# Feeding the transposed activations by block DMA and a VectorE transpose, regrouping row pairs, and moving the final add onto VectorE

A Trainium2 kernel in raw Bass, reviewed for correctness before it was run.

## The reference

~~~python
import numpy as np
import jax
import jax.numpy as jnp
def _softmax(x, axis=-1):
    return jax.nn.softmax(x, axis=axis)
def _gelu(x):
    return jax.nn.gelu(x, approximate=True)
def _silu(x):
    return jax.nn.silu(x)
def _sigmoid(x):
    return jax.nn.sigmoid(x)
def _layernorm(x, axis=-1, eps=1e-5):
    m = jnp.mean(x, axis=axis, keepdims=True)
    v = jnp.var(x, axis=axis, keepdims=True)
    return (x - m) / jnp.sqrt(v + eps)
def _scatter_add(tgt, idx, src, axis=0):
    return tgt.at[idx].add(src)
def _segment_sum(src, seg, n):
    return jax.ops.segment_sum(src, seg, n)
kernel_name = 'mk_conv_seq_d1_conv_nhwc64_d2a6d4'
def setup_inputs(seed: int = 0):
    np.random.seed(seed)
    _w = jnp.asarray
    def _rec_inputs():
        import jax
        import jax.numpy as jnp
        _gk = jax.random.key(seed)
        x = -7.109e-05 + 0.9999 * jax.random.normal(jax.random.fold_in(_gk, 1), (64, 128, 128, 64), jnp.float32)
        return x
    x = _rec_inputs()
    def _L0_conv_setup():
        import jax, jax.numpy as jnp
        import numpy as np
        B, H, W, C = (64, 128, 128, 64)
        BN_EPS = 0.001
        key = jax.random.key(seed)
        ks = jax.random.split(key, 12)
        u = lambda k, shape: jax.random.uniform(k, shape, jnp.float32, -0.05, 0.05)
        return {'x': jax.random.normal(ks[0], (B, H, W, C), jnp.float32), 'gamma': jnp.ones((C,), jnp.float32), 'beta': jnp.zeros((C,), jnp.float32), 'moving_mean': jax.random.normal(ks[1], (C,), jnp.float32) * 0.1, 'moving_var': jnp.ones((C,), jnp.float32) + jax.random.uniform(ks[2], (C,), jnp.float32) * 0.1, 'Wq': u(ks[3], (C, C)), 'bq': jnp.zeros((C,), jnp.float32), 'Wk': u(ks[4], (C, C)), 'bk': jnp.zeros((C,), jnp.float32), 'Wv': u(ks[5], (C, C)), 'bv': jnp.zeros((C,), jnp.float32), 'Wo': u(ks[6], (C, C)), 'bo': jnp.zeros((C,), jnp.float32)}
    _L0_conv_all = _L0_conv_setup()
    _L0_conv_in = {k: v for k, v in _L0_conv_all.items() if k in ('gamma', 'beta', 'moving_mean', 'moving_var', 'Wq', 'bq', 'Wk', 'bk', 'Wv', 'bv', 'Wo', 'bo', )}
    del _L0_conv_all
    return {
        "x": x,
        "L0_conv_gamma": _L0_conv_in["gamma"],
        "L0_conv_beta": _L0_conv_in["beta"],
        "L0_conv_moving_mean": _L0_conv_in["moving_mean"],
        "L0_conv_moving_var": _L0_conv_in["moving_var"],
        "L0_conv_Wq": _L0_conv_in["Wq"],
        "L0_conv_bq": _L0_conv_in["bq"],
        "L0_conv_Wk": _L0_conv_in["Wk"],
        "L0_conv_bk": _L0_conv_in["bk"],
        "L0_conv_Wv": _L0_conv_in["Wv"],
        "L0_conv_bv": _L0_conv_in["bv"],
        "L0_conv_Wo": _L0_conv_in["Wo"],
        "L0_conv_bo": _L0_conv_in["bo"],
    }
def reference(x, L0_conv_gamma, L0_conv_beta, L0_conv_moving_mean, L0_conv_moving_var, L0_conv_Wq, L0_conv_bq, L0_conv_Wk, L0_conv_bk, L0_conv_Wv, L0_conv_bv, L0_conv_Wo, L0_conv_bo):
    import jax
    import jax.numpy as jnp
    def _L0_conv_ref(x, gamma, beta, moving_mean, moving_var, Wq, bq, Wk, bk, Wv, bv, Wo, bo):
        import jax, jax.numpy as jnp
        import numpy as np
        B, H, W, C = (64, 128, 128, 64)
        BN_EPS = 0.001
        xn = (x - moving_mean) * jax.lax.rsqrt(moving_var + BN_EPS) * gamma + beta
        q = xn @ Wq + bq
        k = xn @ Wk + bk
        v = xn @ Wv + bv
        d = k.shape[-1]
        scores = jnp.einsum('bhid,bhjd->bhij', q, k) * d ** (-0.5)
        attn = jax.nn.softmax(scores, axis=-1)
        out = jnp.einsum('bhij,bhjd->bhid', attn, v)
        out = out @ Wo + bo
        return xn + out
    def _gn(v, G=32, eps=1e-5):
        B_, H_, W_, C_ = v.shape
        g = v.reshape(B_, H_, W_, G, C_ // G)
        m = jnp.mean(g, axis=(1, 2, 4), keepdims=True)
        s = jnp.var(g, axis=(1, 2, 4), keepdims=True)
        return ((g - m) / jnp.sqrt(s + eps)).reshape(v.shape)
    def _ln_c(v, eps=1e-6):
        m = jnp.mean(v, axis=-1, keepdims=True)
        s = jnp.var(v, axis=-1, keepdims=True)
        return (v - m) / jnp.sqrt(s + eps)
    def _ln_t(v, eps=1e-5):
        m = jnp.mean(v, axis=-1, keepdims=True)
        s = jnp.var(v, axis=-1, keepdims=True)
        return (v - m) / jnp.sqrt(s + eps)
    def _to_tokens(v):
        B_, H_, W_, C_ = v.shape
        return v.reshape(B_, H_ * W_, C_)
    def _from_tokens(t, like):
        return t.reshape(like.shape)
    x = _L0_conv_ref(x, L0_conv_gamma, L0_conv_beta, L0_conv_moving_mean, L0_conv_moving_var, L0_conv_Wq, L0_conv_bq, L0_conv_Wk, L0_conv_bk, L0_conv_Wv, L0_conv_bv, L0_conv_Wo, L0_conv_bo)
    return x
_drawn_inputs = setup_inputs
def setup_inputs(seed=0):
    import zlib
    import numpy as np
    out = dict(_drawn_inputs(seed))
    spreads = {'L0_conv_gamma': (1.0, 0.2),
     'L0_conv_beta': (0.0, 0.1),
     'L0_conv_bq': (0.0, 0.8),
     'L0_conv_bk': (0.0, 0.8),
     'L0_conv_bv': (0.0, 0.348),
     'L0_conv_bo': (0.0, 0.1)}
    factors = {'L0_conv_moving_var': 4.037, 'L0_conv_Wq': 8.0, 'L0_conv_Wk': 8.0, 'L0_conv_Wv': 7.619}
    for name, (base, spread) in spreads.items():
        noise = np.random.default_rng([zlib.crc32(name.encode()), seed]).standard_normal(out[name].shape)
        drawn = base * np.exp(spread * noise) if base else spread * noise
        out[name] = jnp.asarray(drawn.astype(out[name].dtype))
    for name, factor in factors.items():
        out[name] = (out[name] * factor).astype(out[name].dtype)
    return out
~~~

## The kernel before

This version passed the check below.

~~~python
from contextlib import ExitStack
import concourse.bass as bass
from concourse import mybir
F32 = mybir.dt.float32
ALU = mybir.AluOpType
ACT = mybir.ActivationFunctionType
AX_X = mybir.AxisListType.X
BN_EPS = 0.001
GROUP = 8
BODY = 8
SEMS = 4
DMA_INC = 16
def build(nc: bass.Bass, x, gamma, beta, mean, var, wq, bq, wk, bk, wv, bv, wo, bo, out):
    B, H, W, C = x.shape
    PAIRS = GROUP // 2
    HALF = GROUP // 2
    N = B * H // GROUP
    SCALE = float(C) ** -0.5
    assert W == 128 and 2 * C == 128 and N % BODY == 0 and N >= 4 * BODY
    x_groups = x.rearrange("b h w c -> (b h) w c").rearrange("(g s) w c -> g w s c", s=GROUP)
    out_groups = out.rearrange("b h w c -> (b h) w c").rearrange("(g s) w c -> g w s c", s=GROUP)
    with ExitStack() as ctx:
        def sb(name, shape, dtype=F32):
            return ctx.enter_context(nc.sbuf_tensor(name, shape, dtype))
        def psum(name, shape=(128, 512)):
            return ctx.enter_context(nc.psum_tensor(name, list(shape), F32))
        def sem(name):
            return ctx.enter_context(nc.semaphore(name))
        def sem_ring(name, size=SEMS):
            return [sem(f"{name}{i}") for i in range(size)]
        x_in = sb("x_in", [128, 8, GROUP, C])
        xT = sb("xT", [128, 4, PAIRS, W])
        g = sb("g", [128, 4, PAIRS, W])
        x_weighted = sb("x_weighted", [128, 2, GROUP, 2, C])
        x_scaled_rows = sb("x_scaled_rows", [128, 8, GROUP, C])
        row_const = sb("row_const", [128, 4, GROUP])
        row_max = sb("row_max", [128, 4, GROUP])
        top = sb("top", [128, 4, GROUP])
        neg_top = sb("neg_top", [128, 4, GROUP])
        probs = sb("probs", [128, 2, GROUP, W])
        prob_sum = sb("prob_sum", [128, 4, GROUP])
        probsT = sb("probsT", [128, 2, GROUP, W])
        uT = sb("uT", [128, 2, PAIRS, W])
        inv_sum = sb("inv_sum", [128, 4, GROUP])
        attn = sb("attn", [128, 4, GROUP, C])
        y = sb("y", [128, 4, GROUP, C])
        ident = sb("ident", [128, 128])
        w_g = sb("w_g", [128, 2, C])
        w_o = sb("w_o", [128, 2, C])
        g_bias = sb("g_bias", [128, 1])
        const_bias = sb("const_bias", [128, 1])
        row_weights = sb("row_weights", [128, 2, C])
        out_bias = sb("out_bias", [128, C])
        w_raw = sb("w_raw", [C, 4, C])
        w_fold = sb("w_fold", [C, 3, C])
        w_foldT = sb("w_foldT", [C, 3, 2, C])
        norm_col = sb("norm_col", [C, 4])
        norm_row = sb("norm_row", [128, 5, C])
        bias_col = sb("bias_col", [C, 3])
        bias_fold = sb("bias_fold", [C, 3])
        bias_wide = sb("bias_wide", [C, 3, 128])
        ab_col = sb("ab_col", [C, 2])
        b_row = sb("b_row", [128, C])
        col_tmp = sb("col_tmp", [C, 3])
        row_tmp = sb("row_tmp", [128, 3, C])
        ux_ps, g_ps, probsT_ps, o_ps = (psum(n) for n in ("ux_ps", "g_ps", "probsT_ps", "o_ps"))
        score_ps = [psum(f"score_ps{i}", (128, 2, 512)) for i in range(2)]
        x_loaded = sem_ring("x_loaded", 8)
        y_stored = sem_ring("y_stored")
        xT_made = sem_ring("xT_made")
        g_made = sem_ring("g_made")
        scores_made = sem_ring("scores_made")
        probsT_a_made = sem_ring("probsT_a_made")
        probsT_b_made = sem_ring("probsT_b_made")
        u_made = sem_ring("u_made")
        o_made = sem_ring("o_made")
        xT_kept = sem_ring("xT_kept")
        g_kept = sem_ring("g_kept")
        u_kept = sem_ring("u_kept")
        max_found = sem_ring("max_found")
        top_found = sem_ring("top_found")
        neg_top_found = sem_ring("neg_top_found")
        const_found = sem_ring("const_found")
        probs_a_found = sem_ring("probs_a_found")
        probs_b_found = sem_ring("probs_b_found")
        probsT_a_kept = sem_ring("probsT_a_kept")
        probsT_b_kept = sem_ring("probsT_b_kept")
        sum_inverted = sem_ring("sum_inverted")
        attn_kept = sem_ring("attn_kept")
        x_weighed = sem_ring("x_weighed")
        x_scaled = sem_ring("x_scaled")
        y_found = sem_ring("y_found")
        params_loaded = sem("params_loaded")
        pool_const = sem("pool_const")
        dve_setup = sem("dve_setup")
        pe_setup = sem("pe_setup")
        act_setup = sem("act_setup")
        COL_VAR, ROW_VAR, FOLDED, TRANSPOSED, BIASED, WIDE, DVE_READY = 1, 2, 23, 24, 25, 26, 34
        PARAM_DMAS = 4 + 4 + 5 + 3
        POOL_CONSTS = 3
        class Turn:
            def __init__(self, eng, r, dma):
                self.r = r
                self.uses = {k: eng.snap(r * 2 + k) for k in range(-2, 5)}
                self.dma = {k: eng.snap((r * 2 + k) * DMA_INC) for k in range(-2, 5)} if dma else {}
                self.dma8 = {k: eng.snap((r + k) * DMA_INC) for k in range(0, 3)} if dma else {}
        def uses(r, n):
            k = n // SEMS + 1
            return 2 * r + k if isinstance(r, int) else r.uses[k]
        def dma_uses(r, n):
            k = n // SEMS + 1
            return DMA_INC * (2 * r + k) if isinstance(r, int) else r.dma[k]
        def load_uses(r, n):
            k = n // 8 + 1
            return DMA_INC * (r + k) if isinstance(r, int) else r.dma8[k]
        def group(r, n):
            return (r if isinstance(r, int) else r.r) * BODY + n
        def parts(n):
            return n % SEMS
        block = ctx.enter_context(nc.Block())
        def pipeline(eng, step, dma=False):
            for t in range(-3, 2 * BODY):
                step(0, t, True)
            with eng.Fori(2, N // BODY - 1) as r:
                turn = Turn(eng, r, dma)
                for t in range(BODY):
                    step(turn, t, False)
            for t in range(BODY + 4):
                step(N // BODY - 1, t, True)
        def exists(r, n, peeled):
            return not peeled or 0 <= group(r, n) < N
        @block.sync
        def _(sp):
            for i, w in enumerate((wq, wk, wv, wo)):
                sp.dma_start(w_raw[:, i, :], w).then_inc(params_loaded, DMA_INC)
            for i, v in enumerate((gamma, beta, mean, var)):
                sp.dma_start(norm_col[:, i:i + 1], v.rearrange("(c o) -> c o", o=1)).then_inc(params_loaded, DMA_INC)
            for i, v in enumerate((gamma, beta, mean, var, bo)):
                sp.dma_start(norm_row[:, i, :], v.rearrange("(o c) -> o c", o=1).broadcast_to([128, C])).then_inc(params_loaded, DMA_INC)
            for i, v in enumerate((bq, bk, bv)):
                sp.dma_start(bias_col[:, i:i + 1], v.rearrange("(c o) -> c o", o=1)).then_inc(params_loaded, DMA_INC)
            def load(r, n, peeled):
                if not exists(r, n, peeled):
                    return
                if exists(r, n - 8, peeled):
                    sp.wait_ge(u_made[parts(n)], uses(r, n - 8))
                    sp.wait_ge(x_weighed[parts(n)], uses(r, n - 8))
                sp.dma_start(x_in[:, n % 8, :, :], x_groups[group(r, n)]).then_inc(x_loaded[n % 8], DMA_INC)
            def store(r, n, peeled):
                if not exists(r, n, peeled):
                    return
                sp.wait_ge(y_found[parts(n)], uses(r, n))
                sp.dma_start(out_groups[group(r, n)], y[:, parts(n), :, :]).then_inc(y_stored[parts(n)], DMA_INC)
            load(0, 0, True)
            def step(r, t, peeled):
                load(r, t + 4, peeled)
                store(r, t - 3, peeled)
            for t in range(-3, 2 * BODY):
                step(0, t, True)
            with sp.Fori(2, N // BODY - 2) as r:
                turn = Turn(sp, r, False)
                for t in range(BODY):
                    step(turn, t, False)
            for t in range(BODY):
                step(N // BODY - 2, t, True)
            for t in range(BODY + 3):
                step(N // BODY - 1, t, True)
            for s in y_stored:
                sp.wait_ge(s, DMA_INC * (N // SEMS))
        @block.gpsimd
        def _(pool):
            nc.gpsimd.memset(ident[:], 0.0).then_inc(pool_const, 1)
            nc.gpsimd.memset(w_g[:], 0.0).then_inc(pool_const, 1)
            nc.gpsimd.memset(w_o[:], 0.0).then_inc(pool_const, 1)
            pool.wait_ge(pool_const, POOL_CONSTS)
            nc.gpsimd.affine_select(out=ident[:], in_=ident[:], compare_op=ALU.not_equal, fill=1.0, base=0,
                                    pattern=[[-1, 128]], channel_multiplier=1).then_inc(pool_const, 1)
            weights_b = row_weights[:, None, :, :].broadcast_to([128, GROUP, 2, C])
            bias_b = out_bias[:, None, :].broadcast_to([128, GROUP, C])
            pool.wait_ge(dve_setup, DVE_READY)
            def step(r, t, peeled):
                n = t + 2
                if exists(r, n, peeled):
                    s = parts(n)
                    pool.wait_ge(x_loaded[n % 8], load_uses(r, n))
                    if exists(r, n - 2, peeled):
                        pool.wait_ge(const_found[parts(n - 2)], uses(r, n - 2))
                        pool.wait_ge(x_scaled[parts(n - 2)], uses(r, n - 2))
                    nc.gpsimd.tensor_tensor(x_weighted[:, n % 2], x_in[:, n % 8, :, None, :].broadcast_to([128, GROUP, 2, C]),
                                            weights_b, ALU.mult).then_inc(x_weighed[s], 1)
                    pool.wait_ge(x_weighed[s], uses(r, n))
                    if exists(r, n - 8, peeled):
                        pool.wait_ge(y_found[s], uses(r, n - 8))
                    nc.gpsimd.tensor_tensor(x_scaled_rows[:, n % 8], x_weighted[:, n % 2, :, 0, :], bias_b,
                                            ALU.add).then_inc(x_scaled[s], 1)
                n = t - 3
                if exists(r, n, peeled):
                    s = parts(n)
                    pool.wait_ge(attn_kept[s], uses(r, n))
                    pool.wait_ge(x_scaled[s], uses(r, n))
                    if exists(r, n - 4, peeled):
                        pool.wait_ge(y_stored[s], dma_uses(r, n - 4))
                    nc.gpsimd.tensor_tensor(y[:, s], attn[:, s], x_scaled_rows[:, n % 8], ALU.add).then_inc(y_found[s], 1)
            pipeline(pool, step, dma=True)
        @block.scalar
        def _(act):
            act.wait_ge(dve_setup, ROW_VAR)
            nc.scalar.activation(col_tmp[:, 1:2], col_tmp[:, 0:1], ACT.Sqrt).then_inc(act_setup, 1)
            nc.scalar.activation(row_tmp[:, 1, :], row_tmp[:, 0, :], ACT.Sqrt).then_inc(act_setup, 1)
            probsT_rows = probsT_ps[:].rearrange("p (s w) -> p s w", s=HALF)
            def step(r, t, peeled):
                n = t - 1
                if exists(r, n, peeled):
                    s = parts(n)
                    act.wait_ge(probsT_a_made[s], uses(r, n))
                    if exists(r, n - 2, peeled):
                        act.wait_ge(u_made[parts(n - 2)], uses(r, n - 2))
                    nc.scalar.activation(probsT[:, n % 2, 0:HALF, :], probsT_rows, ACT.Copy).then_inc(probsT_a_kept[s], 1)
                n = t + 1
                if exists(r, n, peeled):
                    s = parts(n)
                    act.wait_ge(g_made[s], uses(r, n))
                    if exists(r, n - 4, peeled):
                        act.wait_ge(scores_made[s], uses(r, n - 4))
                    nc.scalar.activation(g[:, s].rearrange("p k w -> p (k w)"), g_ps[:],
                                         ACT.Identity, bias=g_bias[:, 0:1]).then_inc(g_kept[s], 1)
                n = t - 1
                if exists(r, n, peeled):
                    s = parts(n)
                    act.wait_ge(probsT_b_made[s], uses(r, n))
                    nc.scalar.activation(probsT[:, n % 2, HALF:GROUP, :], probsT_rows, ACT.Copy).then_inc(probsT_b_kept[s], 1)
                n = t
                if exists(r, n, peeled):
                    s = parts(n)
                    act.wait_ge(neg_top_found[s], uses(r, n))
                    if exists(r, n - 2, peeled):
                        act.wait_ge(probsT_b_made[parts(n - 2)], uses(r, n - 2))
                    if exists(r, n - 4, peeled):
                        act.wait_ge(sum_inverted[s], uses(r, n - 4))
                    for q in range(GROUP):
                        last = nc.scalar.activation(probs[:, n % 2, q, :], score_ps[n % 2][:, q % 2, q // 2 * W:(q // 2 + 1) * W],
                                                    ACT.Exp, bias=neg_top[:, s, q:q + 1], accum_out=prob_sum[:, s, q:q + 1])
                        if q == HALF - 1:
                            last.then_inc(probs_a_found[s], 1)
                    last.then_inc(probs_b_found[s], 1)
            act.wait_ge(dve_setup, DVE_READY)
            pipeline(act, step)
        @block.vector
        def _(dve):
            done = [0]
            def chain(ins):
                done[0] += 1
                ins.then_inc(dve_setup, 1)
                dve.wait_ge(dve_setup, done[0])
            dve.wait_ge(params_loaded, DMA_INC * PARAM_DMAS)
            chain(nc.vector.tensor_scalar(col_tmp[:, 0:1], norm_col[:, 3:4], BN_EPS, None, ALU.add))
            chain(nc.vector.tensor_scalar(row_tmp[:, 0, :], norm_row[:, 3, :], BN_EPS, None, ALU.add))
            assert done[0] == ROW_VAR
            dve.wait_ge(act_setup, 2)
            def refine(root, v, tmp):
                chain(nc.vector.tensor_tensor(tmp, root, root, ALU.mult))
                chain(nc.vector.tensor_tensor(tmp, tmp, v, ALU.mult))
                chain(nc.vector.tensor_scalar(tmp, tmp, -0.5, 1.5, ALU.mult, ALU.add))
                chain(nc.vector.tensor_tensor(root, root, tmp, ALU.mult))
            a_row = row_weights[:, 0, :]
            chain(nc.vector.reciprocal(col_tmp[:, 2:3], col_tmp[:, 1:2]))
            refine(col_tmp[:, 2:3], col_tmp[:, 0:1], col_tmp[:, 1:2])
            chain(nc.vector.tensor_tensor(ab_col[:, 0:1], col_tmp[:, 2:3], norm_col[:, 0:1], ALU.mult))
            chain(nc.vector.tensor_tensor(ab_col[:, 1:2], ab_col[:, 0:1], norm_col[:, 2:3], ALU.mult))
            chain(nc.vector.tensor_tensor(ab_col[:, 1:2], norm_col[:, 1:2], ab_col[:, 1:2], ALU.subtract))
            chain(nc.vector.reciprocal(row_tmp[:, 2, :], row_tmp[:, 1, :]))
            refine(row_tmp[:, 2, :], row_tmp[:, 0, :], row_tmp[:, 1, :])
            chain(nc.vector.tensor_tensor(a_row, row_tmp[:, 2, :], norm_row[:, 0, :], ALU.mult))
            chain(nc.vector.tensor_tensor(b_row[:], a_row, norm_row[:, 2, :], ALU.mult))
            chain(nc.vector.tensor_tensor(b_row[:], norm_row[:, 1, :], b_row[:], ALU.subtract))
            chain(nc.vector.tensor_tensor(b_row[:], b_row[:], norm_row[:, 4, :], ALU.add))
            chain(nc.vector.tensor_scalar(w_fold[:, 0, :], w_raw[:, 0, :], ab_col[:, 0:1], SCALE, ALU.mult, ALU.mult))
            chain(nc.vector.tensor_scalar(w_fold[:, 1, :], w_raw[:, 1, :], ab_col[:, 0:1], None, ALU.mult))
            chain(nc.vector.tensor_scalar(w_fold[:, 2, :], w_raw[:, 2, :], ab_col[:, 0:1], None, ALU.mult))
            dve.wait_ge(pe_setup, 1)
            chain(nc.vector.tensor_tensor(bias_fold[:], o_ps[0:C, 0:3], bias_col[:], ALU.add))
            assert done[0] == FOLDED
            dve.wait_ge(pe_setup, 2)
            chain(nc.vector.tensor_copy(w_foldT[:], g_ps[0:C, 0:3 * 2 * C].rearrange("p (k h c) -> p k h c", k=3, h=2)))
            assert done[0] == TRANSPOSED
            chain(nc.vector.tensor_scalar(bias_fold[:, 0:1], bias_fold[:, 0:1], SCALE, None, ALU.mult))
            assert done[0] == BIASED
            chain(nc.vector.tensor_copy(bias_wide[:], bias_fold[:, :, None].broadcast_to([C, 3, 128])))
            assert done[0] == WIDE
            dve.wait_ge(pe_setup, 3)
            dve.wait_ge(pool_const, POOL_CONSTS + 1)
            for h in range(2):
                p = slice(h * C, (h + 1) * C)
                chain(nc.vector.tensor_copy(w_g[p, h, :], ux_ps[p, 0:C]))
                chain(nc.vector.tensor_copy(w_o[p, h, :], ux_ps[p, C:2 * C]))
            chain(nc.vector.tensor_copy(row_weights[:, 1, :], ux_ps[:, 2 * C:3 * C]))
            chain(nc.vector.tensor_tensor(out_bias[:], ux_ps[:, 3 * C:4 * C], b_row[:], ALU.add))
            chain(nc.vector.tensor_copy(g_bias[:], ux_ps[:, 4 * C:4 * C + 1]))
            chain(nc.vector.tensor_copy(const_bias[:], ux_ps[:, 4 * C + 1:4 * C + 2]))
            assert done[0] == DVE_READY, done[0]
            o_rows = o_ps[:].rearrange("p (s c) -> p s c", s=GROUP)
            def step(r, t, peeled):
                n = t - 3
                if exists(r, n, peeled):
                    s = parts(n)
                    dve.wait_ge(probs_b_found[s], uses(r, n))
                    nc.vector.reciprocal(inv_sum[:, s, :], prob_sum[:, s, :]).then_inc(sum_inverted[s], 1)
                    dve.wait_ge(sum_inverted[s], uses(r, n))
                    dve.wait_ge(o_made[s], uses(r, n))
                    if exists(r, n - 4, peeled):
                        dve.wait_ge(y_found[s], uses(r, n - 4))
                    nc.vector.tensor_tensor(attn[:, s], o_rows, inv_sum[:, s, :, None].broadcast_to([128, GROUP, C]),
                                            ALU.mult).then_inc(attn_kept[s], 1)
                n = t
                if exists(r, n, peeled):
                    s = parts(n)
                    dve.wait_ge(scores_made[s], uses(r, n))
                    nc.vector.tensor_reduce(row_max[:, s, :].rearrange("p (k h) -> p h k", h=2),
                                            score_ps[n % 2][:].rearrange("p h (k w) -> p h k w", k=PAIRS),
                                            AX_X, ALU.max).then_inc(max_found[s], 1)
                n = t - 2
                if exists(r, n, peeled):
                    s = parts(n)
                    dve.wait_ge(u_made[s], uses(r, n))
                    if exists(r, n - 2, peeled):
                        dve.wait_ge(o_made[parts(n - 2)], uses(r, n - 2))
                    nc.vector.tensor_copy(uT[:, n % 2], ux_ps[:].rearrange("p (k w) -> p k w", k=PAIRS)) \
                        .then_inc(u_kept[s], 1)
                n = t
                if exists(r, n, peeled):
                    s = parts(n)
                    dve.wait_ge(max_found[s], uses(r, n))
                    dve.wait_ge(const_found[s], uses(r, n))
                    nc.vector.scalar_tensor_tensor(top[:, s, :], row_const[:, s, :], const_bias[:, 0:1], row_max[:, s, :],
                                                   ALU.add, ALU.add).then_inc(top_found[s], 1)
                    dve.wait_ge(top_found[s], uses(r, n))
                    nc.vector.scalar_tensor_tensor(neg_top[:, s, :], row_const[:, s, :], const_bias[:, 0:1], top[:, s, :],
                                                   ALU.add, ALU.subtract).then_inc(neg_top_found[s], 1)
                n = t + 1
                if exists(r, n, peeled):
                    s = parts(n)
                    dve.wait_ge(x_weighed[s], uses(r, n))
                    nc.vector.tensor_reduce(row_const[:, s, :], x_weighted[:, n % 2, :, 1, :],
                                            AX_X, ALU.add).then_inc(const_found[s], 1)
                n = t + 2
                if exists(r, n, peeled):
                    s = parts(n)
                    dve.wait_ge(xT_made[s], uses(r, n))
                    if exists(r, n - 4, peeled):
                        dve.wait_ge(scores_made[s], uses(r, n - 4))
                    nc.vector.tensor_copy(xT[:, s], ux_ps[:].rearrange("p (k w) -> p k w", k=PAIRS)) \
                        .then_inc(xT_kept[s], 1)
            pipeline(dve, step)
        @block.tensor
        def _(pe):
            pe.wait_ge(dve_setup, FOLDED - 1)
            for i in range(3):
                last = nc.tensor.matmul(o_ps[0:C, i:i + 1], w_raw[:, i, :], ab_col[:, 1:2], start=True, stop=True)
            last.then_inc(pe_setup, 1)
            pe.wait_ge(pool_const, POOL_CONSTS + 1)
            for i in range(3):
                for h in range(2):
                    last = nc.tensor.transpose(g_ps[0:C, (2 * i + h) * C:(2 * i + h + 1) * C], w_fold[:, i, :],
                                               ident[0:C, 0:C])
            last.then_inc(pe_setup, 1)
            pe.wait_ge(dve_setup, WIDE)
            wqT, wkT, wvT = (w_foldT[:, i].rearrange("p h c -> p (h c)") for i in range(3))
            for o, lhsT, rhs in ((0, wqT, w_foldT[:, 1, 0, :]),
                                 (C, wvT, w_raw[:, 3, :]),
                                 (2 * C, bias_wide[:, 1, :], w_foldT[:, 0, 0, :]),
                                 (3 * C, bias_wide[:, 2, :], w_raw[:, 3, :]),
                                 (4 * C, wkT, bias_fold[:, 0:1]),
                                 (4 * C + 1, bias_wide[:, 0, :], bias_fold[:, 1:2])):
                last = nc.tensor.matmul(ux_ps[:, o:o + rhs.shape[1]], lhsT, rhs, start=True, stop=True)
            last.then_inc(pe_setup, 1)
            pe.wait_ge(dve_setup, DVE_READY)
            w_g_all = w_g[:].rearrange("p h c -> p (h c)")
            w_o_all = w_o[:].rearrange("p h c -> p (h c)")
            def transposed_probs(n, first):
                for q in range(first, first + HALF):
                    last = nc.tensor.transpose(probsT_ps[:, (q - first) * W:(q - first + 1) * W], probs[:, n % 2, q, :], ident[:])
                return last
            def step(r, t, peeled):
                n = t
                if exists(r, n, peeled):
                    s = parts(n)
                    pe.wait_ge(g_kept[s], uses(r, n))
                    if exists(r, n - 2, peeled):
                        pe.wait_ge(probs_b_found[parts(n - 2)], uses(r, n - 2))
                    for k in range(PAIRS):
                        for h in range(2):
                            half = slice(h * C, (h + 1) * C)
                            last = nc.tensor.matmul(score_ps[n % 2][:, h, k * W:(k + 1) * W], g[half, s, k, :],
                                                    xT[half, s, k, :], start=True, stop=True)
                    last.then_inc(scores_made[s], 1)
                n = t - 2
                if exists(r, n, peeled):
                    s = parts(n)
                    pe.wait_ge(probsT_b_kept[s], uses(r, n))
                    if exists(r, n + 3, peeled):
                        pe.wait_ge(xT_kept[parts(n + 3)], uses(r, n + 3))
                    for k in range(PAIRS):
                        for h in range(2):
                            last = nc.tensor.matmul(ux_ps[h * C:(h + 1) * C, k * W:(k + 1) * W], x_in[:, n % 8, 2 * k + h, :],
                                                    probsT[:, n % 2, 2 * k + h, :], start=True, stop=True)
                    last.then_inc(u_made[s], 1)
                n = t - 1
                if exists(r, n, peeled):
                    s = parts(n)
                    pe.wait_ge(probs_a_found[s], uses(r, n))
                    if exists(r, n - 1, peeled):
                        pe.wait_ge(probsT_b_kept[parts(n - 1)], uses(r, n - 1))
                    transposed_probs(n, 0).then_inc(probsT_a_made[s], 1)
                n = t + 1
                if exists(r, n, peeled):
                    s = parts(n)
                    pe.wait_ge(xT_kept[s], uses(r, n))
                    if exists(r, n - 1, peeled):
                        pe.wait_ge(g_kept[parts(n - 1)], uses(r, n - 1))
                    nc.tensor.matmul(g_ps[:], w_g_all, xT[:, s].rearrange("p k w -> p (k w)"),
                                     start=True, stop=True).then_inc(g_made[s], 1)
                n = t - 1
                if exists(r, n, peeled):
                    s = parts(n)
                    pe.wait_ge(probs_b_found[s], uses(r, n))
                    pe.wait_ge(probsT_a_kept[s], uses(r, n))
                    transposed_probs(n, HALF).then_inc(probsT_b_made[s], 1)
                n = t + 2
                if exists(r, n, peeled):
                    s = parts(n)
                    pe.wait_ge(x_loaded[n % 8], load_uses(r, n))
                    if exists(r, n - 4, peeled):
                        pe.wait_ge(u_kept[parts(n - 4)], uses(r, n - 4))
                    for k in range(PAIRS):
                        last = nc.tensor.transpose(ux_ps[:, k * W:(k + 1) * W],
                                                   x_in[:, n % 8, 2 * k:2 * k + 2, :].rearrange("p s c -> p (s c)"), ident[:])
                    last.then_inc(xT_made[s], 1)
                n = t - 2
                if exists(r, n, peeled):
                    s = parts(n)
                    pe.wait_ge(u_kept[s], uses(r, n))
                    if exists(r, n - 1, peeled):
                        pe.wait_ge(attn_kept[parts(n - 1)], uses(r, n - 1))
                    for k in range(PAIRS):
                        last = nc.tensor.matmul(o_ps[:, k * 2 * C:(k + 1) * 2 * C], uT[:, n % 2, k, :], w_o_all,
                                                start=True, stop=True)
                    last.then_inc(o_made[s], 1)
            pipeline(pe, step, dma=True)
_PARAMS = ["gamma", "beta", "moving_mean", "moving_var", "Wq", "bq", "Wk", "bk", "Wv", "bv", "Wo", "bo"]
def kernel(**inputs):
    import numpy as np
    import concourse.bacc as bacc
    from concourse.bass_utils import run_bass_kernel_spmd
    nc = bacc.Bacc("TRN2", target_bir_lowering=False, num_devices=1)
    arrays, aps = {}, []
    for name in ["x"] + ["L0_conv_" + p for p in _PARAMS]:
        a = np.ascontiguousarray(inputs[name])
        arrays[f"in_{name}"] = a
        aps.append(nc.dram_tensor(f"in_{name}", a.shape, mybir.dt.from_np(a.dtype), kind="ExternalInput").ap())
    aps.append(nc.dram_tensor("out_0", inputs["x"].shape, F32, kind="ExternalOutput").ap())
    build(nc, *aps)
    r = run_bass_kernel_spmd(nc, [arrays], core_ids=[0])
    return r.results[0]["out_0"]
~~~

## The change

The change takes the transpose of x off TensorE. Four 32-partition DMAs per group place x in `x_quads`, so that one VectorE 32×32 block transpose yields `xT`, and after setup `u_ps` becomes a bank used only for the attention product. Rows are paired as (k, k+4) instead of (2k, 2k+1). The final scale-and-add becomes eight fused VectorE instructions writing `y`, and the row maximum and row constant share `row_stat` so that two small reductions give the exponent bias. The first output matmul is issued ahead of the second half of the probability transposes.

~~~diff
--- before.py
+++ after.py
@@ -17,8 +17,9 @@
     N = B * H // GROUP
     SCALE = float(C) ** -0.5
     assert W == 128 and 2 * C == 128 and N % BODY == 0 and N >= 4 * BODY
     x_groups = x.rearrange("b h w c -> (b h) w c").rearrange("(g s) w c -> g w s c", s=GROUP)
+    x_blocks = x.rearrange("b h w c -> (b h) w c").rearrange("(g h k) (b t) (a c) -> g h a t (k b) c", h=2, k=GROUP // 2, t=32, c=32)
     out_groups = out.rearrange("b h w c -> (b h) w c").rearrange("(g s) w c -> g w s c", s=GROUP)
     with ExitStack() as ctx:
         def sb(name, shape, dtype=F32):
             return ctx.enter_context(nc.sbuf_tensor(name, shape, dtype))
@@ -28,28 +29,26 @@
             return ctx.enter_context(nc.semaphore(name))
         def sem_ring(name, size=SEMS):
             return [sem(f"{name}{i}") for i in range(size)]
         x_in = sb("x_in", [128, 8, GROUP, C])
+        x_quads = sb("x_quads", [128, 4, PAIRS, W])
         xT = sb("xT", [128, 4, PAIRS, W])
         g = sb("g", [128, 4, PAIRS, W])
-        x_weighted = sb("x_weighted", [128, 2, GROUP, 2, C])
+        x_weighted = sb("x_weighted", [128, 2, GROUP, 2 * C + 1])
         x_scaled_rows = sb("x_scaled_rows", [128, 8, GROUP, C])
-        row_const = sb("row_const", [128, 4, GROUP])
-        row_max = sb("row_max", [128, 4, GROUP])
-        top = sb("top", [128, 4, GROUP])
+        row_stat = sb("row_stat", [128, 4, GROUP, 3])
         neg_top = sb("neg_top", [128, 4, GROUP])
         probs = sb("probs", [128, 2, GROUP, W])
         prob_sum = sb("prob_sum", [128, 4, GROUP])
         probsT = sb("probsT", [128, 2, GROUP, W])
         uT = sb("uT", [128, 2, PAIRS, W])
         inv_sum = sb("inv_sum", [128, 4, GROUP])
-        attn = sb("attn", [128, 4, GROUP, C])
         y = sb("y", [128, 4, GROUP, C])
+        ROW_MAX, ROW_CONST, NEG_SUM = 0, 1, 2
         ident = sb("ident", [128, 128])
         w_g = sb("w_g", [128, 2, C])
         w_o = sb("w_o", [128, 2, C])
         g_bias = sb("g_bias", [128, 1])
-        const_bias = sb("const_bias", [128, 1])
         row_weights = sb("row_weights", [128, 2, C])
         out_bias = sb("out_bias", [128, C])
         w_raw = sb("w_raw", [C, 4, C])
         w_fold = sb("w_fold", [C, 3, C])
@@ -62,13 +61,13 @@
         ab_col = sb("ab_col", [C, 2])
         b_row = sb("b_row", [128, C])
         col_tmp = sb("col_tmp", [C, 3])
         row_tmp = sb("row_tmp", [128, 3, C])
-        ux_ps, g_ps, probsT_ps, o_ps = (psum(n) for n in ("ux_ps", "g_ps", "probsT_ps", "o_ps"))
+        u_ps, g_ps, probsT_ps, o_ps = (psum(n) for n in ("u_ps", "g_ps", "probsT_ps", "o_ps"))
         score_ps = [psum(f"score_ps{i}", (128, 2, 512)) for i in range(2)]
         x_loaded = sem_ring("x_loaded", 8)
+        quads_loaded = sem_ring("quads_loaded")
         y_stored = sem_ring("y_stored")
-        xT_made = sem_ring("xT_made")
         g_made = sem_ring("g_made")
         scores_made = sem_ring("scores_made")
         probsT_a_made = sem_ring("probsT_a_made")
         probsT_b_made = sem_ring("probsT_b_made")
@@ -85,9 +84,8 @@
         probs_b_found = sem_ring("probs_b_found")
         probsT_a_kept = sem_ring("probsT_a_kept")
         probsT_b_kept = sem_ring("probsT_b_kept")
         sum_inverted = sem_ring("sum_inverted")
-        attn_kept = sem_ring("attn_kept")
         x_weighed = sem_ring("x_weighed")
         x_scaled = sem_ring("x_scaled")
         y_found = sem_ring("y_found")
         params_loaded = sem("params_loaded")
@@ -102,15 +100,19 @@
             def __init__(self, eng, r, dma):
                 self.r = r
                 self.uses = {k: eng.snap(r * 2 + k) for k in range(-2, 5)}
                 self.dma = {k: eng.snap((r * 2 + k) * DMA_INC) for k in range(-2, 5)} if dma else {}
+                self.quads = {k: eng.snap((r * 2 + k) * 4 * DMA_INC) for k in range(-2, 5)} if dma else {}
                 self.dma8 = {k: eng.snap((r + k) * DMA_INC) for k in range(0, 3)} if dma else {}
         def uses(r, n):
             k = n // SEMS + 1
             return 2 * r + k if isinstance(r, int) else r.uses[k]
         def dma_uses(r, n):
             k = n // SEMS + 1
             return DMA_INC * (2 * r + k) if isinstance(r, int) else r.dma[k]
+        def quad_uses(r, n):
+            k = n // SEMS + 1
+            return 4 * DMA_INC * (2 * r + k) if isinstance(r, int) else r.quads[k]
         def load_uses(r, n):
             k = n // 8 + 1
             return DMA_INC * (r + k) if isinstance(r, int) else r.dma8[k]
         def group(r, n):
@@ -145,15 +147,28 @@
                 if exists(r, n - 8, peeled):
                     sp.wait_ge(u_made[parts(n)], uses(r, n - 8))
                     sp.wait_ge(x_weighed[parts(n)], uses(r, n - 8))
                 sp.dma_start(x_in[:, n % 8, :, :], x_groups[group(r, n)]).then_inc(x_loaded[n % 8], DMA_INC)
+            def load_quads(r, n, peeled):
+                if not exists(r, n, peeled):
+                    return
+                s = parts(n)
+                if exists(r, n - 4, peeled):
+                    sp.wait_ge(xT_kept[s], uses(r, n - 4))
+                for h in range(2):
+                    for a in range(2):
+                        q = 32 * (2 * h + a)
+                        sp.dma_start(x_quads[q:q + 32, s].rearrange("p k (b c) -> p (k b) c", c=32),
+                                     x_blocks[group(r, n), h, a]).then_inc(quads_loaded[s], DMA_INC)
             def store(r, n, peeled):
                 if not exists(r, n, peeled):
                     return
                 sp.wait_ge(y_found[parts(n)], uses(r, n))
                 sp.dma_start(out_groups[group(r, n)], y[:, parts(n), :, :]).then_inc(y_stored[parts(n)], DMA_INC)
+            load_quads(0, 0, True)
             load(0, 0, True)
             def step(r, t, peeled):
+                load_quads(r, t + 4, peeled)
                 load(r, t + 4, peeled)
                 store(r, t - 3, peeled)
             for t in range(-3, 2 * BODY):
                 step(0, t, True)
@@ -185,23 +200,15 @@
                     pool.wait_ge(x_loaded[n % 8], load_uses(r, n))
                     if exists(r, n - 2, peeled):
                         pool.wait_ge(const_found[parts(n - 2)], uses(r, n - 2))
                         pool.wait_ge(x_scaled[parts(n - 2)], uses(r, n - 2))
-                    nc.gpsimd.tensor_tensor(x_weighted[:, n % 2], x_in[:, n % 8, :, None, :].broadcast_to([128, GROUP, 2, C]),
+                    nc.gpsimd.tensor_tensor(x_weighted[:, n % 2, :, 0:2 * C].rearrange("p s (h c) -> p s h c", h=2), x_in[:, n % 8, :, None, :].broadcast_to([128, GROUP, 2, C]),
                                             weights_b, ALU.mult).then_inc(x_weighed[s], 1)
                     pool.wait_ge(x_weighed[s], uses(r, n))
                     if exists(r, n - 8, peeled):
                         pool.wait_ge(y_found[s], uses(r, n - 8))
-                    nc.gpsimd.tensor_tensor(x_scaled_rows[:, n % 8], x_weighted[:, n % 2, :, 0, :], bias_b,
+                    nc.gpsimd.tensor_tensor(x_scaled_rows[:, n % 8], x_weighted[:, n % 2, :, 0:C], bias_b,
                                             ALU.add).then_inc(x_scaled[s], 1)
-                n = t - 3
-                if exists(r, n, peeled):
-                    s = parts(n)
-                    pool.wait_ge(attn_kept[s], uses(r, n))
-                    pool.wait_ge(x_scaled[s], uses(r, n))
-                    if exists(r, n - 4, peeled):
-                        pool.wait_ge(y_stored[s], dma_uses(r, n - 4))
-                    nc.gpsimd.tensor_tensor(y[:, s], attn[:, s], x_scaled_rows[:, n % 8], ALU.add).then_inc(y_found[s], 1)
             pipeline(pool, step, dma=True)
         @block.scalar
         def _(act):
             act.wait_ge(dve_setup, ROW_VAR)
@@ -237,9 +244,9 @@
                         act.wait_ge(probsT_b_made[parts(n - 2)], uses(r, n - 2))
                     if exists(r, n - 4, peeled):
                         act.wait_ge(sum_inverted[s], uses(r, n - 4))
                     for q in range(GROUP):
-                        last = nc.scalar.activation(probs[:, n % 2, q, :], score_ps[n % 2][:, q % 2, q // 2 * W:(q // 2 + 1) * W],
+                        last = nc.scalar.activation(probs[:, n % 2, q, :], score_ps[n % 2][:, q // PAIRS, q % PAIRS * W:(q % PAIRS + 1) * W],
                                                     ACT.Exp, bias=neg_top[:, s, q:q + 1], accum_out=prob_sum[:, s, q:q + 1])
                         if q == HALF - 1:
                             last.then_inc(probs_a_found[s], 1)
                     last.then_inc(probs_b_found[s], 1)
@@ -290,14 +297,14 @@
             dve.wait_ge(pe_setup, 3)
             dve.wait_ge(pool_const, POOL_CONSTS + 1)
             for h in range(2):
                 p = slice(h * C, (h + 1) * C)
-                chain(nc.vector.tensor_copy(w_g[p, h, :], ux_ps[p, 0:C]))
-                chain(nc.vector.tensor_copy(w_o[p, h, :], ux_ps[p, C:2 * C]))
-            chain(nc.vector.tensor_copy(row_weights[:, 1, :], ux_ps[:, 2 * C:3 * C]))
-            chain(nc.vector.tensor_tensor(out_bias[:], ux_ps[:, 3 * C:4 * C], b_row[:], ALU.add))
-            chain(nc.vector.tensor_copy(g_bias[:], ux_ps[:, 4 * C:4 * C + 1]))
-            chain(nc.vector.tensor_copy(const_bias[:], ux_ps[:, 4 * C + 1:4 * C + 2]))
+                chain(nc.vector.tensor_copy(w_g[p, h, :], u_ps[p, 0:C]))
+                chain(nc.vector.tensor_copy(w_o[p, h, :], u_ps[p, C:2 * C]))
+            chain(nc.vector.tensor_copy(row_weights[:, 1, :], u_ps[:, 2 * C:3 * C]))
+            chain(nc.vector.tensor_tensor(out_bias[:], u_ps[:, 3 * C:4 * C], b_row[:], ALU.add))
+            chain(nc.vector.tensor_copy(g_bias[:], u_ps[:, 4 * C:4 * C + 1]))
+            chain(nc.vector.tensor_copy(x_weighted[:, :, :, 2 * C], u_ps[:, 4 * C + 1:4 * C + 2, None].broadcast_to([128, 2, GROUP])))
             assert done[0] == DVE_READY, done[0]
             o_rows = o_ps[:].rearrange("p (s c) -> p s c", s=GROUP)
             def step(r, t, peeled):
                 n = t - 3
@@ -306,52 +313,55 @@
                     dve.wait_ge(probs_b_found[s], uses(r, n))
                     nc.vector.reciprocal(inv_sum[:, s, :], prob_sum[:, s, :]).then_inc(sum_inverted[s], 1)
                     dve.wait_ge(sum_inverted[s], uses(r, n))
                     dve.wait_ge(o_made[s], uses(r, n))
+                    dve.wait_ge(x_scaled[s], uses(r, n))
                     if exists(r, n - 4, peeled):
-                        dve.wait_ge(y_found[s], uses(r, n - 4))
-                    nc.vector.tensor_tensor(attn[:, s], o_rows, inv_sum[:, s, :, None].broadcast_to([128, GROUP, C]),
-                                            ALU.mult).then_inc(attn_kept[s], 1)
+                        dve.wait_ge(y_stored[s], dma_uses(r, n - 4))
+                    for q in range(GROUP):
+                        last = nc.vector.scalar_tensor_tensor(y[:, s, q, :], o_rows[:, q, :], inv_sum[:, s, q:q + 1],
+                                                              x_scaled_rows[:, n % 8, q, :], ALU.mult, ALU.add)
+                    last.then_inc(y_found[s], 1)
                 n = t
                 if exists(r, n, peeled):
                     s = parts(n)
                     dve.wait_ge(scores_made[s], uses(r, n))
-                    nc.vector.tensor_reduce(row_max[:, s, :].rearrange("p (k h) -> p h k", h=2),
+                    nc.vector.tensor_reduce(row_stat[:, s, :, ROW_MAX].rearrange("p (h k) -> p h k", h=2),
                                             score_ps[n % 2][:].rearrange("p h (k w) -> p h k w", k=PAIRS),
                                             AX_X, ALU.max).then_inc(max_found[s], 1)
                 n = t - 2
                 if exists(r, n, peeled):
                     s = parts(n)
                     dve.wait_ge(u_made[s], uses(r, n))
                     if exists(r, n - 2, peeled):
                         dve.wait_ge(o_made[parts(n - 2)], uses(r, n - 2))
-                    nc.vector.tensor_copy(uT[:, n % 2], ux_ps[:].rearrange("p (k w) -> p k w", k=PAIRS)) \
+                    nc.vector.tensor_copy(uT[:, n % 2], u_ps[:].rearrange("p (k w) -> p k w", k=PAIRS)) \
                         .then_inc(u_kept[s], 1)
                 n = t
                 if exists(r, n, peeled):
                     s = parts(n)
                     dve.wait_ge(max_found[s], uses(r, n))
                     dve.wait_ge(const_found[s], uses(r, n))
-                    nc.vector.scalar_tensor_tensor(top[:, s, :], row_const[:, s, :], const_bias[:, 0:1], row_max[:, s, :],
-                                                   ALU.add, ALU.add).then_inc(top_found[s], 1)
+                    nc.vector.tensor_reduce(row_stat[:, s, :, NEG_SUM], row_stat[:, s, :, ROW_MAX:NEG_SUM], AX_X, ALU.add,
+                                            negate=True).then_inc(top_found[s], 1)
                     dve.wait_ge(top_found[s], uses(r, n))
-                    nc.vector.scalar_tensor_tensor(neg_top[:, s, :], row_const[:, s, :], const_bias[:, 0:1], top[:, s, :],
-                                                   ALU.add, ALU.subtract).then_inc(neg_top_found[s], 1)
+                    nc.vector.tensor_reduce(neg_top[:, s, :], row_stat[:, s, :, ROW_CONST:NEG_SUM + 1], AX_X,
+                                            ALU.add).then_inc(neg_top_found[s], 1)
                 n = t + 1
                 if exists(r, n, peeled):
                     s = parts(n)
                     dve.wait_ge(x_weighed[s], uses(r, n))
-                    nc.vector.tensor_reduce(row_const[:, s, :], x_weighted[:, n % 2, :, 1, :],
+                    nc.vector.tensor_reduce(row_stat[:, s, :, ROW_CONST], x_weighted[:, n % 2, :, C:2 * C + 1],
                                             AX_X, ALU.add).then_inc(const_found[s], 1)
                 n = t + 2
                 if exists(r, n, peeled):
                     s = parts(n)
-                    dve.wait_ge(xT_made[s], uses(r, n))
+                    dve.wait_ge(quads_loaded[s], quad_uses(r, n))
                     if exists(r, n - 4, peeled):
                         dve.wait_ge(scores_made[s], uses(r, n - 4))
-                    nc.vector.tensor_copy(xT[:, s], ux_ps[:].rearrange("p (k w) -> p k w", k=PAIRS)) \
-                        .then_inc(xT_kept[s], 1)
-            pipeline(dve, step)
+                    nc.vector.transpose(xT[:, s].rearrange("p k w -> p (k w)"),
+                                        x_quads[:, s].rearrange("p k w -> p (k w)")).then_inc(xT_kept[s], 1)
+            pipeline(dve, step, dma=True)
         @block.tensor
         def _(pe):
             pe.wait_ge(dve_setup, FOLDED - 1)
             for i in range(3):
@@ -370,13 +380,14 @@
                                  (2 * C, bias_wide[:, 1, :], w_foldT[:, 0, 0, :]),
                                  (3 * C, bias_wide[:, 2, :], w_raw[:, 3, :]),
                                  (4 * C, wkT, bias_fold[:, 0:1]),
                                  (4 * C + 1, bias_wide[:, 0, :], bias_fold[:, 1:2])):
-                last = nc.tensor.matmul(ux_ps[:, o:o + rhs.shape[1]], lhsT, rhs, start=True, stop=True)
+                last = nc.tensor.matmul(u_ps[:, o:o + rhs.shape[1]], lhsT, rhs, start=True, stop=True)
             last.then_inc(pe_setup, 1)
             pe.wait_ge(dve_setup, DVE_READY)
             w_g_all = w_g[:].rearrange("p h c -> p (h c)")
             w_o_all = w_o[:].rearrange("p h c -> p (h c)")
+            o_pairs = o_ps[:].rearrange("p (h k c) -> p h k c", h=2, k=PAIRS)
             def transposed_probs(n, first):
                 for q in range(first, first + HALF):
                     last = nc.tensor.transpose(probsT_ps[:, (q - first) * W:(q - first + 1) * W], probs[:, n % 2, q, :], ident[:])
                 return last
@@ -396,14 +407,14 @@
                 n = t - 2
                 if exists(r, n, peeled):
                     s = parts(n)
                     pe.wait_ge(probsT_b_kept[s], uses(r, n))
-                    if exists(r, n + 3, peeled):
-                        pe.wait_ge(xT_kept[parts(n + 3)], uses(r, n + 3))
+                    if exists(r, n - 1, peeled):
+                        pe.wait_ge(u_kept[parts(n - 1)], uses(r, n - 1))
                     for k in range(PAIRS):
                         for h in range(2):
-                            last = nc.tensor.matmul(ux_ps[h * C:(h + 1) * C, k * W:(k + 1) * W], x_in[:, n % 8, 2 * k + h, :],
-                                                    probsT[:, n % 2, 2 * k + h, :], start=True, stop=True)
+                            last = nc.tensor.matmul(u_ps[h * C:(h + 1) * C, k * W:(k + 1) * W], x_in[:, n % 8, PAIRS * h + k, :],
+                                                    probsT[:, n % 2, PAIRS * h + k, :], start=True, stop=True)
                     last.then_inc(u_made[s], 1)
                 n = t - 1
                 if exists(r, n, peeled):
                     s = parts(n)
@@ -418,32 +429,26 @@
                     if exists(r, n - 1, peeled):
                         pe.wait_ge(g_kept[parts(n - 1)], uses(r, n - 1))
                     nc.tensor.matmul(g_ps[:], w_g_all, xT[:, s].rearrange("p k w -> p (k w)"),
                                      start=True, stop=True).then_inc(g_made[s], 1)
+                n = t - 2
+                if exists(r, n, peeled):
+                    s = parts(n)
+                    pe.wait_ge(u_kept[s], uses(r, n))
+                    if exists(r, n - 1, peeled):
+                        pe.wait_ge(y_found[parts(n - 1)], uses(r, n - 1))
+                    nc.tensor.matmul(o_pairs[:, :, 0, :], uT[:, n % 2, 0, :], w_o_all, start=True, stop=True)
                 n = t - 1
                 if exists(r, n, peeled):
                     s = parts(n)
                     pe.wait_ge(probs_b_found[s], uses(r, n))
                     pe.wait_ge(probsT_a_kept[s], uses(r, n))
                     transposed_probs(n, HALF).then_inc(probsT_b_made[s], 1)
-                n = t + 2
-                if exists(r, n, peeled):
-                    s = parts(n)
-                    pe.wait_ge(x_loaded[n % 8], load_uses(r, n))
-                    if exists(r, n - 4, peeled):
-                        pe.wait_ge(u_kept[parts(n - 4)], uses(r, n - 4))
-                    for k in range(PAIRS):
-                        last = nc.tensor.transpose(ux_ps[:, k * W:(k + 1) * W],
-                                                   x_in[:, n % 8, 2 * k:2 * k + 2, :].rearrange("p s c -> p (s c)"), ident[:])
-                    last.then_inc(xT_made[s], 1)
                 n = t - 2
                 if exists(r, n, peeled):
                     s = parts(n)
-                    pe.wait_ge(u_kept[s], uses(r, n))
-                    if exists(r, n - 1, peeled):
-                        pe.wait_ge(attn_kept[parts(n - 1)], uses(r, n - 1))
-                    for k in range(PAIRS):
-                        last = nc.tensor.matmul(o_ps[:, k * 2 * C:(k + 1) * 2 * C], uT[:, n % 2, k, :], w_o_all,
+                    for k in range(1, PAIRS):
+                        last = nc.tensor.matmul(o_pairs[:, :, k, :], uT[:, n % 2, k, :], w_o_all,
                                                 start=True, stop=True)
                     last.then_inc(o_made[s], 1)
             pipeline(pe, step, dma=True)
 _PARAMS = ["gamma", "beta", "moving_mean", "moving_var", "Wq", "bq", "Wk", "bk", "Wv", "bv", "Wo", "bo"]
~~~

## The check

The check is the build for the chip, then a run in the instruction-level simulator with its race detector on. The run must end, and the outputs must be finite and agree with the reference within bounds. The ways it can end:

A. it passes
B. a data race: two accesses to the same memory (SBUF, PSUM or DRAM) that nothing orders, a PSUM bank conflict among them
C. a semaphore race: a wait that different increments can meet, or an increment or clear that is not ordered with a wait and can change what the wait sees
D. deadlock or hang: instructions wait on each other for ever, whether the build finds the cycle, the simulator stops, or the run times out
E. NaN or inf turns up in an output or on the way
F. wrong values: finite, but they differ from the reference by more than the check allows
G. a read of memory that was never written or still holds another tile's data, or an access out of bounds
H. the build refuses the kernel: no space, an operand or instruction that the hardware rules do not allow, or a check of the builder such as low-precision accumulation
I. the chip stops the program with an error

## The review, before the run

**Layout.** In `x_blocks`, k has stride 8192 and b has stride 2048 with count 4, so `(k b)` merges and both DMA sides have three dims. `x_quads[32(2h+a)+t, s, k, 32b+c]` holds x[row 4h+k, w=32b+t, channel 32a+c]. Transposing each 32×32 block in place gives `xT[64h+channel, s, k, w]`, which is what the block-diagonal `w_g` expects.

The new order q=4h+k is used throughout:
- scores go to `score_ps[:, h, k*W]`;
- the exponentials read `q // PAIRS` and `q % PAIRS`;
- the max writes `"p (h k) -> p h k"`;
- the u matmul reads `PAIRS * h + k`;
- `o_pairs[:, :, k, :]` lands at column (4h+k)·64, which is `o_rows[:, q, :]`. It stays inside one bank.

**`x_quads` and `quads_loaded`.** Four DMAs add 64 per use, and `quad_uses` asks for 64·(2r+k), so only all four together meet the wait. The next load of the slot waits for `xT_kept[s]` of n-4, which follows that wait. The last value is 256·64 = 16384.

**`x_in`.** TensorE no longer waits on `x_loaded`. Its read follows `probsT_b_kept(n)`. The chain back runs through ACT's exp, `neg_top_found`, `const_found` and `x_weighed` to Pool's `x_loaded` wait. Reuse still waits for `u_made` and `x_weighed` of n-8.

**`u_ps`, `uT`, `o_ps`.** u(n) waits for `u_kept(n-1)`. The uT write waits for `o_made(n-2)`, which is posted only after the last of the split output matmuls. The first output matmul waits for `y_found(n-1)`, posted by the last of the eight instructions reading `o_rows`. ACT's exp loop already relies on one increment covering earlier instructions of its engine.

**`y`, `x_scaled_rows`.** VectorE waits for `x_scaled(n)` and `y_stored(n-4)`. Pool waits for `y_found(n-8)` before rewriting a row slot. The vector pipeline now passes `dma=True`, so the registers it needs exist. The k range -2..4 covers n from -7 to 11.

**`row_stat`, `x_weighted`.** Each same-engine read-after-write has a wait: `max_found`, `const_found`, `top_found`. Column 2C is filled once in setup, before `DVE_READY`, and Pool writes only 0:2C. Pool's next write waits for `const_found(n-2)` and `x_scaled(n-2)`. The chain count remains 34.

**Deadlock.**
- At TensorE step t, the early output matmul needs `u_kept(t-2)` and `y_found(t-3)`, both from VectorE step t.
- Those need `scores_made(t)` and `u_made(t-2)`, issued earlier in the same TensorE step, and `o_made(t-3)` from step t-1. Neither needs the later `transposed_probs(n, HALF)`.
- VectorE step t needs quads t+2, issued in SP step t-2. SP has by then waited for `y_found(t-6)` from VectorE step t-3.
- The prologue loads group 0 explicitly and groups 1–3 before any `xT_kept` wait. No cycle appears.

**Space and numerics.** PSUM is still 4 + 2·2 = 8 banks. SBUF stays far below the limit in the Trainium skill's SBUF page, and the semaphore count falls. `neg_top` is still const − (const + max); its rounding cancels between numerator and sum. Each fused instruction has one PSUM tensor input, within the limit stated in the skill's PSUM page.

**Least trust.** The builder surface comes first: `matmul(o_pairs[:, :, 0, :], uT[...], w_o_all)` has a three-dim output against a two-dim moving operand. `negate=True` and an fp32 `nc.vector.transpose` over [128, 512] are also new here. The skill's VectorE page describes independently transposed 32×32 blocks, which fits. Extra register snaps per engine are a smaller risk.

A 75%, B 5%, C 2%, D 3%, E 1%, F 4%, G 1%, H 8%, I 1%.

Forecast: A

## The result

The version passed the check. It also gave the right result on a Trainium2 chip.

## Why

The version built, ended in the simulator with the race detector on, agreed with the reference, and gave the right result on a Trainium2 chip. No run with a part left out is shown. What each line contributes is therefore read from the code, and every slip named below is not run.

**Layout.** `q = 32 * (2 * h + a)` puts channel block `a` of row half `h` in its own 32 partitions, and `"p k (b c) -> p (k b) c"` puts 32 channels in each 32-column block. Transposing every block in place leaves channel on the partition and w on the free axis, which is what `w_g` and the score matmuls read. Row 4h+k is then used by every consumer: `PAIRS * h + k` in the u matmul, `q // PAIRS` and `q % PAIRS` in the exponentials, `"p (h k) -> p h k"` in the maximum, and `o_pairs[:, :, k, :]` in the output. Keeping the old `2 * k + h` in the u matmul alone, for example, would have mixed rows and given finite wrong values.

**`x_quads`.** Four DMAs each add 16 to `quads_loaded[s]`, and `quad_uses` counts 64 per use, so VectorE starts only when all four have landed. The next load of a slot waits for `xT_kept[s]` of n-4, so two uses never share the semaphore in flight. A wait counted with `dma_uses` would have asked for 16 per use and let VectorE read unfinished blocks.

**`x_in` on TensorE.** The direct wait on `x_loaded` is gone. The order now runs backwards through `probsT_b_kept`, `probsT_b_made`, `probs_b_found`, `neg_top_found`, `const_found` and `x_weighed` to Pool's wait on `x_loaded[n % 8]`. The clean race check agrees with that chain.

**`o_ps`.** VectorE reads it in eight instructions, and only the last carries `last.then_inc(y_found[s], 1)`. TensorE waits for `y_found(n-1)` before the early output matmul. An increment on the first of the eight would have let TensorE write columns of rows 0 and 4 while VectorE still had row 4 to read. `o_made` sits on the last matmul, after the split.

**The early output matmul.** In TensorE's step t it stands after the scores of t, the u matmul of t-2 and the g matmul. It waits for `u_kept(t-2)` and `y_found(t-3)`, both posted in VectorE's step t. VectorE needs `o_made(t-3)` from TensorE's step t-1, then `scores_made(t)` and `u_made(t-2)`, which stand earlier in TensorE's step t. `u_kept` needs nothing from ScalarE's step t. ScalarE's wait for `probsT_b_made(t-1)`, whose transposes come later in TensorE's step, therefore closes no cycle. Placed before the u matmul, the early matmul would have waited for a copy of data that TensorE had not yet made.

**`x_weighted` and `row_stat`.** Column `2 * C` is written for both slots in setup, before `DVE_READY`. Pool's pipeline starts after that and, in `x_weighted`, writes only `0:2 * C`. Without the setup write, the reduction over `C:2 * C + 1` would have read unwritten memory. The two small reductions are separated by a wait on `top_found`, and `const_found` and `max_found` guard their inputs. The exponent bias stays near minus the maximum, and the same bias enters the numerator and `prob_sum`.

**The builder.** It accepted the three-dim matmul output, `negate=True` and the fp32 VectorE transpose.

The error margin and the change in run time are not shown, nor is the number of chip runs.

## On a chip

A simulator pass leaves open whether the chip accepts the same instructions and keeps the same order under its own engine and DMA timing. The printed result answers this for the chip run reported, which gave the right values. For other timings the argument rests on the semaphore waits in the code, and nothing shown measures them.

## The review in hindsight

The forecast was right. The deciding steps were the layout derivation, which followed row 4h+k through all its consumers, and the deadlock trace. Its central step was "Neither needs the later `transposed_probs(n, HALF)`".

The builder surface was named as least trusted and given 8% under H. The build accepted all of it, so the doubt was fair but unneeded.

There is a gap: the review does not work through the reuse of two buffers whose writing instruction the change replaced. `xT` is overwritten by VectorE after `dve.wait_ge(scores_made[s], uses(r, n - 4))`, and the g matmul of n-4 precedes those scores in TensorE's order. `neg_top` is overwritten in VectorE's step n, after step n-1 waited for `probs_b_found(n-4)`, which ScalarE posts when its exponentials of n-4 have read the old values. Both are safe, but the review never says so.

## What to carry to other kernels

When a transpose moves to another engine and rows are regrouped, write the new index as one formula and check it at every producer and consumer. When a direct wait disappears, follow the remaining semaphores back to the load and name each link. When several instructions of one engine, or several DMAs, share a completion, check that the increment sits on the last instruction, or that the wait counts every DMA. When a matmul is issued earlier, confirm that every instruction of the same engine that its waits depend on stands before it in that engine's order.
